# Rework of the tensor engine's wait bookkeeping for turns and pair selection, and of the final layer and output path

A Trainium2 kernel in raw Bass, reviewed for correctness before it was run.

## The reference

~~~python
import numpy as np
import jax
import jax.numpy as jnp
def _softmax(x, axis=-1):
    return jax.nn.softmax(x, axis=axis)
def _gelu(x):
    return jax.nn.gelu(x, approximate=True)
def _silu(x):
    return jax.nn.silu(x)
def _sigmoid(x):
    return jax.nn.sigmoid(x)
def _layernorm(x, axis=-1, eps=1e-05):
    m = jnp.mean(x, axis=axis, keepdims=True)
    v = jnp.var(x, axis=axis, keepdims=True)
    return (x - m) / jnp.sqrt(v + eps)
def _scatter_add(tgt, idx, src, axis=0):
    return tgt.at[idx].add(src)
def _segment_sum(src, seg, n):
    return jax.ops.segment_sum(src, seg, n)
kernel_name = 'mk_dlrm_tower_d1_rec_r8_59fab8'
def setup_inputs(seed: int=0):
    np.random.seed(seed)
    _w = jnp.asarray
    def _rec_inputs():
        import jax
        import jax.numpy as jnp
        _tk = jax.random.key(seed)
        dense_ctx = jax.random.normal(jax.random.fold_in(_tk, 190), (512, 16), jnp.float32)
        ids = jnp.stack([jax.random.randint(jax.random.fold_in(_tk, 200 + f), (512,), 0, v, jnp.int32) for f, v in enumerate([1250, 12500, 1250, 1250, 1000, 1000, 125000, 12500, 1250, 125000, 1250, 1000, 12500, 1000, 1000, 12500, 1000, 125000, 1250, 1000, 12500, 1250, 1000, 1250, 1000, 1250, 1000, 1250, 1000, 12500, 1250, 1000, 1250, 12500, 1250, 1250, 1000, 1000, 1000])], axis=1)
        tbl_0 = 0.05 * jax.random.normal(jax.random.fold_in(_tk, 500 + 0), (1250, 64), jnp.float32)
        tbl_1 = 0.05 * jax.random.normal(jax.random.fold_in(_tk, 500 + 1), (12500, 64), jnp.float32)
        tbl_2 = 0.05 * jax.random.normal(jax.random.fold_in(_tk, 500 + 2), (1250, 64), jnp.float32)
        tbl_3 = 0.05 * jax.random.normal(jax.random.fold_in(_tk, 500 + 3), (1250, 64), jnp.float32)
        tbl_4 = 0.05 * jax.random.normal(jax.random.fold_in(_tk, 500 + 4), (1000, 64), jnp.float32)
        tbl_5 = 0.05 * jax.random.normal(jax.random.fold_in(_tk, 500 + 5), (1000, 64), jnp.float32)
        tbl_6 = 0.05 * jax.random.normal(jax.random.fold_in(_tk, 500 + 6), (125000, 64), jnp.float32)
        tbl_7 = 0.05 * jax.random.normal(jax.random.fold_in(_tk, 500 + 7), (12500, 64), jnp.float32)
        tbl_8 = 0.05 * jax.random.normal(jax.random.fold_in(_tk, 500 + 8), (1250, 64), jnp.float32)
        tbl_9 = 0.05 * jax.random.normal(jax.random.fold_in(_tk, 500 + 9), (125000, 64), jnp.float32)
        tbl_10 = 0.05 * jax.random.normal(jax.random.fold_in(_tk, 500 + 10), (1250, 64), jnp.float32)
        tbl_11 = 0.05 * jax.random.normal(jax.random.fold_in(_tk, 500 + 11), (1000, 64), jnp.float32)
        tbl_12 = 0.05 * jax.random.normal(jax.random.fold_in(_tk, 500 + 12), (12500, 64), jnp.float32)
        tbl_13 = 0.05 * jax.random.normal(jax.random.fold_in(_tk, 500 + 13), (1000, 64), jnp.float32)
        tbl_14 = 0.05 * jax.random.normal(jax.random.fold_in(_tk, 500 + 14), (1000, 64), jnp.float32)
        tbl_15 = 0.05 * jax.random.normal(jax.random.fold_in(_tk, 500 + 15), (12500, 64), jnp.float32)
        tbl_16 = 0.05 * jax.random.normal(jax.random.fold_in(_tk, 500 + 16), (1000, 64), jnp.float32)
        tbl_17 = 0.05 * jax.random.normal(jax.random.fold_in(_tk, 500 + 17), (125000, 64), jnp.float32)
        tbl_18 = 0.05 * jax.random.normal(jax.random.fold_in(_tk, 500 + 18), (1250, 64), jnp.float32)
        tbl_19 = 0.05 * jax.random.normal(jax.random.fold_in(_tk, 500 + 19), (1000, 64), jnp.float32)
        tbl_20 = 0.05 * jax.random.normal(jax.random.fold_in(_tk, 500 + 20), (12500, 64), jnp.float32)
        tbl_21 = 0.05 * jax.random.normal(jax.random.fold_in(_tk, 500 + 21), (1250, 64), jnp.float32)
        tbl_22 = 0.05 * jax.random.normal(jax.random.fold_in(_tk, 500 + 22), (1000, 64), jnp.float32)
        tbl_23 = 0.05 * jax.random.normal(jax.random.fold_in(_tk, 500 + 23), (1250, 64), jnp.float32)
        tbl_24 = 0.05 * jax.random.normal(jax.random.fold_in(_tk, 500 + 24), (1000, 64), jnp.float32)
        tbl_25 = 0.05 * jax.random.normal(jax.random.fold_in(_tk, 500 + 25), (1250, 64), jnp.float32)
        tbl_26 = 0.05 * jax.random.normal(jax.random.fold_in(_tk, 500 + 26), (1000, 64), jnp.float32)
        tbl_27 = 0.05 * jax.random.normal(jax.random.fold_in(_tk, 500 + 27), (1250, 64), jnp.float32)
        tbl_28 = 0.05 * jax.random.normal(jax.random.fold_in(_tk, 500 + 28), (1000, 64), jnp.float32)
        tbl_29 = 0.05 * jax.random.normal(jax.random.fold_in(_tk, 500 + 29), (12500, 64), jnp.float32)
        tbl_30 = 0.05 * jax.random.normal(jax.random.fold_in(_tk, 500 + 30), (1250, 64), jnp.float32)
        tbl_31 = 0.05 * jax.random.normal(jax.random.fold_in(_tk, 500 + 31), (1000, 64), jnp.float32)
        tbl_32 = 0.05 * jax.random.normal(jax.random.fold_in(_tk, 500 + 32), (1250, 64), jnp.float32)
        tbl_33 = 0.05 * jax.random.normal(jax.random.fold_in(_tk, 500 + 33), (12500, 64), jnp.float32)
        tbl_34 = 0.05 * jax.random.normal(jax.random.fold_in(_tk, 500 + 34), (1250, 64), jnp.float32)
        tbl_35 = 0.05 * jax.random.normal(jax.random.fold_in(_tk, 500 + 35), (1250, 64), jnp.float32)
        tbl_36 = 0.05 * jax.random.normal(jax.random.fold_in(_tk, 500 + 36), (1000, 64), jnp.float32)
        tbl_37 = 0.05 * jax.random.normal(jax.random.fold_in(_tk, 500 + 37), (1000, 64), jnp.float32)
        tbl_38 = 0.05 * jax.random.normal(jax.random.fold_in(_tk, 500 + 38), (1000, 64), jnp.float32)
        _rk = jax.random.fold_in(_tk, 7)
        W_top1 = 0.0363456 * jax.random.normal(jax.random.fold_in(_tk, 801), (757, 512), jnp.float32)
        W_top2 = 0.0441942 * jax.random.normal(jax.random.fold_in(_tk, 802), (512, 256), jnp.float32)
        W_top3 = 0.0625 * jax.random.normal(jax.random.fold_in(_tk, 803), (256, 1), jnp.float32)
        b_top1 = jnp.zeros((512,), jnp.float32)
        b_top2 = jnp.zeros((256,), jnp.float32)
        return (dense_ctx, ids, tbl_0, tbl_1, tbl_2, tbl_3, tbl_4, tbl_5, tbl_6, tbl_7, tbl_8, tbl_9, tbl_10, tbl_11, tbl_12, tbl_13, tbl_14, tbl_15, tbl_16, tbl_17, tbl_18, tbl_19, tbl_20, tbl_21, tbl_22, tbl_23, tbl_24, tbl_25, tbl_26, tbl_27, tbl_28, tbl_29, tbl_30, tbl_31, tbl_32, tbl_33, tbl_34, tbl_35, tbl_36, tbl_37, tbl_38, W_top1, b_top1, W_top2, b_top2, W_top3)
    dense_ctx, ids, tbl_0, tbl_1, tbl_2, tbl_3, tbl_4, tbl_5, tbl_6, tbl_7, tbl_8, tbl_9, tbl_10, tbl_11, tbl_12, tbl_13, tbl_14, tbl_15, tbl_16, tbl_17, tbl_18, tbl_19, tbl_20, tbl_21, tbl_22, tbl_23, tbl_24, tbl_25, tbl_26, tbl_27, tbl_28, tbl_29, tbl_30, tbl_31, tbl_32, tbl_33, tbl_34, tbl_35, tbl_36, tbl_37, tbl_38, W_top1, b_top1, W_top2, b_top2, W_top3 = _rec_inputs()
    def _L0_rec_setup():
        import jax, jax.numpy as jnp
        import numpy as np
        NUM_FIELDS = 39
        _ROW, _COL = np.triu_indices(NUM_FIELDS, k=1)
        key = jax.random.key(seed)
        x = jax.random.normal(key, (2048, NUM_FIELDS, 64), dtype=jnp.float32)
        return {'x': x}
    _L0_rec_all = _L0_rec_setup()
    _L0_rec_in = {k: v for k, v in _L0_rec_all.items() if k in ()}
    del _L0_rec_all
    return {'dense_ctx': dense_ctx, 'ids': ids, 'tbl_0': tbl_0, 'tbl_1': tbl_1, 'tbl_2': tbl_2, 'tbl_3': tbl_3, 'tbl_4': tbl_4, 'tbl_5': tbl_5, 'tbl_6': tbl_6, 'tbl_7': tbl_7, 'tbl_8': tbl_8, 'tbl_9': tbl_9, 'tbl_10': tbl_10, 'tbl_11': tbl_11, 'tbl_12': tbl_12, 'tbl_13': tbl_13, 'tbl_14': tbl_14, 'tbl_15': tbl_15, 'tbl_16': tbl_16, 'tbl_17': tbl_17, 'tbl_18': tbl_18, 'tbl_19': tbl_19, 'tbl_20': tbl_20, 'tbl_21': tbl_21, 'tbl_22': tbl_22, 'tbl_23': tbl_23, 'tbl_24': tbl_24, 'tbl_25': tbl_25, 'tbl_26': tbl_26, 'tbl_27': tbl_27, 'tbl_28': tbl_28, 'tbl_29': tbl_29, 'tbl_30': tbl_30, 'tbl_31': tbl_31, 'tbl_32': tbl_32, 'tbl_33': tbl_33, 'tbl_34': tbl_34, 'tbl_35': tbl_35, 'tbl_36': tbl_36, 'tbl_37': tbl_37, 'tbl_38': tbl_38, 'W_top1': W_top1, 'b_top1': b_top1, 'W_top2': W_top2, 'b_top2': b_top2, 'W_top3': W_top3}
def reference(dense_ctx, ids, tbl_0, tbl_1, tbl_2, tbl_3, tbl_4, tbl_5, tbl_6, tbl_7, tbl_8, tbl_9, tbl_10, tbl_11, tbl_12, tbl_13, tbl_14, tbl_15, tbl_16, tbl_17, tbl_18, tbl_19, tbl_20, tbl_21, tbl_22, tbl_23, tbl_24, tbl_25, tbl_26, tbl_27, tbl_28, tbl_29, tbl_30, tbl_31, tbl_32, tbl_33, tbl_34, tbl_35, tbl_36, tbl_37, tbl_38, W_top1, b_top1, W_top2, b_top2, W_top3):
    import jax
    import jax.numpy as jnp
    def _L0_rec_ref(x):
        import jax, jax.numpy as jnp
        import numpy as np
        NUM_FIELDS = 39
        _ROW, _COL = np.triu_indices(NUM_FIELDS, k=1)
        s = jnp.sum(x, axis=-1)
        return s[:, _ROW] * s[:, _COL]
    e = jnp.stack([tbl_0[ids[:, 0]], tbl_1[ids[:, 1]], tbl_2[ids[:, 2]], tbl_3[ids[:, 3]], tbl_4[ids[:, 4]], tbl_5[ids[:, 5]], tbl_6[ids[:, 6]], tbl_7[ids[:, 7]], tbl_8[ids[:, 8]], tbl_9[ids[:, 9]], tbl_10[ids[:, 10]], tbl_11[ids[:, 11]], tbl_12[ids[:, 12]], tbl_13[ids[:, 13]], tbl_14[ids[:, 14]], tbl_15[ids[:, 15]], tbl_16[ids[:, 16]], tbl_17[ids[:, 17]], tbl_18[ids[:, 18]], tbl_19[ids[:, 19]], tbl_20[ids[:, 20]], tbl_21[ids[:, 21]], tbl_22[ids[:, 22]], tbl_23[ids[:, 23]], tbl_24[ids[:, 24]], tbl_25[ids[:, 25]], tbl_26[ids[:, 26]], tbl_27[ids[:, 27]], tbl_28[ids[:, 28]], tbl_29[ids[:, 29]], tbl_30[ids[:, 30]], tbl_31[ids[:, 31]], tbl_32[ids[:, 32]], tbl_33[ids[:, 33]], tbl_34[ids[:, 34]], tbl_35[ids[:, 35]], tbl_36[ids[:, 36]], tbl_37[ids[:, 37]], tbl_38[ids[:, 38]]], axis=1)
    z = _L0_rec_ref(e)
    z = z.reshape(z.shape[0], -1)
    h = jnp.concatenate([z, dense_ctx], axis=1)
    h = jnp.maximum(h @ W_top1 + b_top1, 0.0)
    h = jnp.maximum(h @ W_top2 + b_top2, 0.0)
    y = h @ W_top3
    return y
_drawn_inputs = setup_inputs
def setup_inputs(seed=0):
    import zlib
    import numpy as np
    out = dict(_drawn_inputs(seed))
    spreads = {'b_top1': (0.0, 0.1), 'b_top2': (0.0, 0.1)}
    factors = {}
    for name, (base, spread) in spreads.items():
        noise = np.random.default_rng([zlib.crc32(name.encode()), seed]).standard_normal(out[name].shape)
        drawn = base * np.exp(spread * noise) if base else spread * noise
        out[name] = jnp.asarray(drawn.astype(out[name].dtype))
    for name, factor in factors.items():
        out[name] = (out[name] * factor).astype(out[name].dtype)
    return out
~~~

## The kernel before

This version passed the check below.

~~~python
from contextlib import ExitStack
import numpy as np
import concourse.bass as bass
from concourse import mybir
P = 128
BATCH, NUM_FIELDS, DIM, DENSE = 512, 39, 64, 16
HIDDEN1, HIDDEN2 = 512, 256
TILES = BATCH // P
SPLIT = 3
SET = 32
BLOCKS = {0: 10, 1: 98, 2: 10, 3: 10, 4: 8, 5: 8, 6: 977, 7: 98, 8: 10, 9: 977, 10: 10, 11: 8, 12: 98,
          13: 8, 14: 8, 15: 98, 16: 8, 17: 977, 18: 10, 19: 8, 20: 98, 21: 10, 22: 8, 23: 10, 24: 8,
          25: 10, 26: 8, 27: 10, 28: 8, 29: 98, 30: 10, 31: 8, 32: 10, 33: 98, 34: 10, 35: 10, 36: 8,
          37: 8, 38: 8}
WIDE, NARROW = 10, 8
SMALL = [f for f in range(NUM_FIELDS) if BLOCKS[f] == NARROW] + [f for f in range(NUM_FIELDS) if BLOCKS[f] == WIDE]
LARGE = [f for f in range(NUM_FIELDS) if BLOCKS[f] > WIDE]
NS, NL = len(SMALL), len(LARGE)
GROUPS = [(0, 5, NARROW), (5, 5, NARROW), (10, 5, NARROW), (15, 4, WIDE), (19, 4, WIDE), (23, 3, WIDE), (26, 3, WIDE)]
FIRST_BLOCK = [sum(n * b for _, n, b in GROUPS[:g]) for g in range(len(GROUPS) + 1)]
ALL_BLOCKS = FIRST_BLOCK[-1]
SET_START = [0, 10, 19, NS]
PLACE = {}
for _i, _f in enumerate(SMALL):
    _s = max(s for s in range(3) if SET_START[s] <= _i)
    PLACE[_f] = SET * _s + SPLIT * (_i - SET_START[_s])
for _i, _f in enumerate(LARGE):
    PLACE[_f] = SET * 3 + SPLIT * _i
CHUNK_PAIRS = [105, 128, 128, 128, 128, 124]
CHUNK_ROWS = [CHUNK_PAIRS[0] + DENSE + 1] + CHUNK_PAIRS[1:]
CHUNKS = len(CHUNK_PAIRS)
def chunks_of_pairs():
    small = {f: n for n, f in enumerate(SMALL)}
    late = [GROUPS[g][0] for g in (3, 4, 5, 6)]
    both_small, one_large = [[] for _ in range(5)], [[] for _ in range(5)]
    for i in range(NUM_FIELDS):
        for j in range(i + 1, NUM_FIELDS):
            stage = sum(max(small.get(i, -1), small.get(j, -1)) >= n for n in late)
            (both_small if i in small and j in small else one_large)[stage].append((i, j))
    middle = both_small[1] + both_small[2]
    queue = (both_small[0] + middle[:128] + one_large[0] + one_large[1] + one_large[2] + middle[128:]
             + both_small[3] + one_large[3] + both_small[4] + one_large[4])
    assert len(queue) == sum(CHUNK_PAIRS) == NUM_FIELDS * (NUM_FIELDS - 1) // 2
    return [queue[sum(CHUNK_PAIRS[:c]):sum(CHUNK_PAIRS[:c + 1])] for c in range(CHUNKS)]
QUADS = -(-NS // 2)
HALF_SUMMED, HALF_WIDTH = {1: (3, 5), 2: (3, 5), 3: (2, 4), 4: (0, 1)}, 8
ACT_SUMMED = {4: [3], 5: [0], 6: [0]}
STEPS = [((0,), 0, 4), ((2,), 0, 2), ((1,), 0, 2), ((1,), 2, 4), ((3,), 0, 2), ((2, 3), 2, 3), ((4,), 0, 3),
         ((5,), 0, 3), ((2, 3, 4, 5), 3, 4)]
SELECTOR = {c: 1 + 2 * n for n, c in enumerate(dict.fromkeys(c for chunks, _, _ in STEPS for c in chunks))}
FIRST_SELECTORS = 5
TURNS = [(0, 64, 0, 4), (96, 128, 0, 2), (0, 96, 0, 4), (96, 128, 2, 3), (64, 96, 0, 4), (64, 96, 0, 4),
         (96, 128, 3, 4)]
def build(nc, ids, tables, large, consts, selectors, quad_w, w1, w2, dense_t, out):
    fp32, bf16, i32 = mybir.dt.float32, mybir.dt.bfloat16, mybir.dt.int32
    ALU, ACT, AX = mybir.AluOpType, mybir.ActivationFunctionType, mybir.AxisListType
    with ExitStack() as ctx:
        def sb(name, shape, dt):
            return ctx.enter_context(nc.sbuf_tensor(name, shape, dt))
        def sem(name):
            return ctx.enter_context(nc.semaphore(name))
        n_ids = TILES * NS
        ids_sb = sb("ids_sb", [P, TILES * NL + 2 * n_ids], i32)
        gather_ids = ids_sb[:, 0:TILES * NL]
        block_ids = ids_sb[:, TILES * NL:TILES * NL + n_ids]
        flat_ids = ids_sb[:, TILES * NL + n_ids:]
        block_of = sb("block_of", [P, n_ids], i32)
        row_of = sb("row_of", [P, n_ids], i32)
        row_sq = sb("row_sq", [P, n_ids], i32)
        row_sq_digit = sb("row_sq_digit", [P, 2, n_ids], i32)
        digits = sb("digits", [P, 3, n_ids], bf16)
        query = sb("query", [3, NS * BATCH], bf16)
        quad_w_sb = sb("quad_w_sb", [3, P], bf16)
        consts_sb = sb("consts_sb", [P, 1 + WIDE + 4 + P], fp32)
        one_minus_sq = consts_sb[:, 0:1]
        block_iota = consts_sb[:, 1:1 + WIDE]
        b2_sb = consts_sb[:, 1 + WIDE:3 + WIDE]
        w3_sb = consts_sb[:, 3 + WIDE:5 + WIDE]
        ident_f = consts_sb[:, 5 + WIDE:]
        sel_sb = sb("sel_sb", [P, 2 * CHUNKS + 1, P], bf16)
        ident = sel_sb[:, 0, :]
        tables_sb = sb("tables_sb", [P, ALL_BLOCKS, DIM], fp32)
        gathered = sb("gathered", [P, TILES, NL, DIM], fp32)
        row_sums = sb("row_sums", [P, ALL_BLOCKS], fp32)
        row_rest = sb("row_rest", [P, ALL_BLOCKS], fp32)
        row_parts = sb("row_parts", [P, SPLIT * ALL_BLOCKS], bf16)
        large_sums = sb("large_sums", [P, TILES, NL], fp32)
        large_rest = sb("large_rest", [P, TILES, NL], fp32)
        onehot = sb("onehot", [P, NS, BATCH], bf16)
        mask = sb("mask", [P, TILES * ALL_BLOCKS], bf16)
        masked = sb("masked", [P, 2, 512], fp32)
        parts = sb("parts", [P, TILES, P], bf16)
        parts_t = sb("parts_t", [P, BATCH], bf16)
        zeros = sb("zeros", [P, 512], bf16)
        left = sb("left", [P, 2, 512], fp32)
        z = sb("z", [P, CHUNKS, BATCH], fp32)
        w1_sb = sb("w1_sb", [P, CHUNKS, HIDDEN1], fp32)
        w2_sb = sb("w2_sb", [P, HIDDEN1 // P, HIDDEN2], fp32)
        h1 = sb("h1", [P, HIDDEN1 // P, BATCH], fp32)
        h2 = sb("h2", [P, HIDDEN2 // P, BATCH], fp32)
        warm = sb("warm", [P, 1], fp32)
        y_columns = sb("y_columns", [P, TILES], fp32)
        y = sb("y", [TILES, P], fp32)
        h1_ps = ctx.enter_context(nc.psum_tensor("h1_ps", [P, HIDDEN1 // P, 512], fp32))
        pair_ps = ctx.enter_context(nc.psum_tensor("pair_ps", [P, 2, 512], fp32))
        look_ps = ctx.enter_context(nc.psum_tensor("look_ps", [P, 512], fp32))
        turn_ps = ctx.enter_context(nc.psum_tensor("turn_ps", [P, 512], fp32))
        turn_bf = turn_ps[:, :].bitcast(bf16)
        def half_blocks(g):
            return [FIRST_BLOCK[g] + f * GROUPS[g][2] for f in HALF_SUMMED[g]]
        def half_ps(g):
            a, b = half_blocks(g)
            bank = h1_ps[:, 3, :] if g == 4 else pair_ps[:, g % 2, :]
            return bank[:, 0:(b - a) * HALF_WIDTH].rearrange("p (c w) -> p c w", w=HALF_WIDTH)
        def quad_banks(u):
            return h1_ps[:, 2 * (u % 2):2 * (u % 2) + 2, :]
        h2_ps = [look_ps, turn_ps]
        y_ps = h1_ps[:, 0, 0:TILES]
        y_turned_ps = h1_ps[0:TILES, 1, 0:P]
        ids_loaded = sem("ids_loaded")
        consts_loaded = sem("consts_loaded")
        quad_w_loaded = sem("quad_w_loaded")
        sel_loaded = [sem(f"sel_loaded_{n}") for n in range(2)]
        tables_loaded = [[sem(f"tables_loaded_{g}_{half}") for half in range(2)] for g in range(len(GROUPS))]
        w1_loaded = [sem(f"w1_loaded_{c}") for c in range(CHUNKS)]
        w2_loaded = sem("w2_loaded")
        dense_loaded = sem("dense_loaded")
        query_loaded = sem("query_loaded")
        rows_gathered = [sem(f"rows_gathered_{t}") for t in range(TILES)]
        out_stored = sem("out_stored")
        warmup_ready = sem("warmup_ready")
        zeros_set = sem("zeros_set")
        dve_steps = sem("dve_steps")
        digits_ready = sem("digits_ready")
        quads_ready = sem("quads_ready")
        half_summed = sem("half_summed")
        rows_summed = sem("rows_summed")
        rows_summed_act = sem("rows_summed_act")
        onehots_ready = sem("onehots_ready")
        row_parts_ready = sem("row_parts_ready")
        lookups_ready = sem("lookups_ready")
        lookups_masked = sem("lookups_masked")
        small_parts_ready = sem("small_parts_ready")
        large_parts_ready = sem("large_parts_ready")
        turned = sem("turned")
        parts_t_ready = sem("parts_t_ready")
        pairs_selected = sem("pairs_selected")
        left_copied = sem("left_copied")
        z_ready = sem("z_ready")
        layer1_done = sem("layer1_done")
        h1_ready = [sem(f"h1_ready_{m}") for m in range(HIDDEN1 // P)]
        layer2_done = sem("layer2_done")
        h2_ready = [sem(f"h2_ready_{m}") for m in range(HIDDEN2 // P)]
        layer3_done = sem("layer3_done")
        y_columns_ready = sem("y_columns_ready")
        y_turned = sem("y_turned")
        y_ready = sem("y_ready")
        block = ctx.enter_context(nc.Block())
        @block.sync
        def _(sp):
            sp.dma_start(ids_sb[:, :], ids).then_inc(ids_loaded, 16)
            issued = []
            def load(dst, src, loaded):
                if len(issued) >= 3:
                    sp.wait_ge(issued[-3], 16)
                sp.dma_start(dst, src).then_inc(loaded, 16)
                issued.append(loaded)
            def load_tables(g):
                (_, count, blocks), a = GROUPS[g], FIRST_BLOCK[g]
                middle = a + count // 2 * blocks
                for n, part in enumerate((slice(a, middle), slice(middle, FIRST_BLOCK[g + 1]))):
                    load(tables_sb[:, part, :], tables[:, part, :], tables_loaded[g][n])
            def load_w1(c):
                load(w1_sb[:, c, :], w1[:, c, :], w1_loaded[c])
            load_tables(0)
            sp.wait_ge(digits_ready, 1)
            for k in range(3):
                sp.dma_start(query[k:k + 1, :].rearrange("k (p n) -> k p n", p=P), digits[:, k, :])\
                  .then_inc(query_loaded, 16)
            load_tables(1)
            load_tables(2)
            load_tables(3)
            load(sel_sb[:, 0:FIRST_SELECTORS, :], selectors[:, 0:FIRST_SELECTORS, :], sel_loaded[0])
            load(z[CHUNK_PAIRS[0]:CHUNK_ROWS[0], 0, :], dense_t, dense_loaded)
            load_w1(0)
            load_tables(4)
            load(sel_sb[:, FIRST_SELECTORS:, :], selectors[:, FIRST_SELECTORS:, :], sel_loaded[1])
            load_w1(2)
            load_tables(5)
            load_w1(1)
            load_tables(6)
            for c in range(3, CHUNKS):
                load_w1(c)
            load(w2_sb[:, :, :], w2, w2_loaded)
            sp.wait_ge(y_ready, 1)
            sp.dma_start(out.rearrange("(t p) a -> t (p a)", p=P), y[:, :]).then_inc(out_stored, 16)
            sp.wait_ge(out_stored, 16)
        @block.gpsimd
        def _(pool):
            pool.memset(zeros[:, :], 0.0).then_inc(warmup_ready, 1)
            pool.memset(parts[:, :, :], 0.0).then_inc(zeros_set, 1)
            pool.memset(parts_t[:, :], 0.0).then_inc(zeros_set, 1)
            pool.wait_ge(ids_loaded, 16)
            for t in range(TILES):
                for n in range(NL):
                    k = t * NL + n
                    pool.indirect_dma_start(
                        out=gathered[:, t, n, :], out_offset=None, in_=large[n],
                        in_offset=bass.IndirectOffsetOnAxis(ap=gather_ids[:, k:k + 1], axis=0))\
                        .then_inc(rows_gathered[t], 16)
        @block.scalar
        def _(act):
            act.dma_start(consts_sb[:, :], consts).then_inc(consts_loaded, 16)
            act.dma_start(quad_w_sb[:, :], quad_w).then_inc(quad_w_loaded, 16)
            act.wait_ge(consts_loaded, 16)
            nc.scalar.activation(warm[:, :], one_minus_sq, ACT.Relu)
            def make_onehots(first, end):
                for u in range(first, end):
                    fields = min(2, NS - 2 * u)
                    act.wait_ge(quads_ready, u + 1)
                    nc.scalar.activation(onehot[:, 2 * u:2 * u + fields, :], quad_banks(u)[:, 0:fields, :], ACT.Relu,
                                         bias=one_minus_sq).then_inc(onehots_ready, 1)
            def sum_field_rows(g, f):
                _, count, blocks = GROUPS[g]
                act.wait_ge(tables_loaded[g][f >= count // 2], 16)
                for c in range(FIRST_BLOCK[g] + f * blocks, FIRST_BLOCK[g] + (f + 1) * blocks):
                    last = nc.scalar.activation(tables_sb[:, c, :], tables_sb[:, c, :], ACT.Copy,
                                                accum_out=row_sums[:, c:c + 1])
                last.then_inc(rows_summed_act, 1)
            def copy_turn(n):
                c0, c1, t0, t1 = TURNS[n]
                act.wait_ge(turned, n + 1)
                if n == 0:
                    act.wait_ge(zeros_set, 2)
                nc.scalar.activation(parts_t[c0:c1, t0 * P:t1 * P], turn_bf[c0:c1, t0 * P:t1 * P],
                                     ACT.Copy)\
                  .then_inc(parts_t_ready, 1)
            def copy_left(n):
                chunks, t0, t1 = STEPS[n]
                width = len(chunks) * (t1 - t0) * P
                act.wait_ge(pairs_selected, n + 1)
                if n >= 2:
                    act.wait_ge(z_ready, n - 1)
                nc.scalar.activation(left[:, n % 2, 0:width], pair_ps[:, 0, 0:width], ACT.Copy)\
                  .then_inc(left_copied, 1)
            def relu1(m):
                act.wait_ge(layer1_done, m + 1)
                nc.scalar.activation(h1[:, m, :], h1_ps[:, m, :], ACT.Relu).then_inc(h1_ready[m], 1)
            make_onehots(0, 14)
            copy_turn(0)
            make_onehots(14, QUADS)
            copy_left(0)
            sum_field_rows(4, 3)
            copy_turn(1)
            copy_left(1)
            sum_field_rows(5, 0)
            copy_turn(2)
            copy_left(2)
            copy_left(3)
            sum_field_rows(6, 0)
            copy_left(4)
            copy_turn(3)
            copy_left(5)
            copy_turn(4)
            copy_left(6)
            copy_turn(5)
            copy_left(7)
            copy_turn(6)
            copy_left(8)
            relu1(0)
            relu1(2)
            act.wait_ge(layer2_done, 1)
            nc.scalar.activation(h2[:, 0, :], h2_ps[0][:, :], ACT.Relu, bias=b2_sb[:, 0:1]).then_inc(h2_ready[0], 1)
        @block.tensor
        def _(pe):
            def quads(first, end, between=lambda u: keep_warm(2)):
                for u in range(first, end):
                    if u >= 2:
                        pe.wait_ge(onehots_ready, u - 1)
                    for f in range(2 * u, min(2 * u + 2, NS)):
                        last = nc.tensor.matmul(quad_banks(u)[:, f % 2, :], quad_w_sb[:, :],
                                                query[:, f * BATCH:(f + 1) * BATCH], start=True, stop=True)
                    last.then_inc(quads_ready, 1)
                    between(u)
            def half_sum(g, part=0, of=1):
                a, b = half_blocks(g)
                products = DIM // HALF_WIDTH
                if part == 0:
                    pe.wait_ge(tables_loaded[g][HALF_SUMMED[g][0] >= GROUPS[g][1] // 2], 16)
                    if g == 3:
                        pe.wait_ge(rows_summed, 1)
                for k in range(part * products // of, (part + 1) * products // of):
                    last = nc.tensor.matmul(half_ps(g), ident_f,
                                            tables_sb[:, a:b, k * HALF_WIDTH:(k + 1) * HALF_WIDTH],
                                            start=(k == 0), stop=(k == products - 1))
                if part == of - 1:
                    last.then_inc(half_summed, 1)
            def keep_warm(n, bank=turn_ps):
                for _ in range(n):
                    nc.tensor.matmul(bank[:, :], zeros[:, 0:P], zeros[:, :], start=True, stop=True)
            def lookups(g):
                first, count, blocks = GROUPS[g]
                n = SPLIT * blocks
                pe.wait_ge(row_parts_ready, g + 1)
                pe.wait_ge(onehots_ready, (first + count + 1) // 2)
                if g >= 1:
                    pe.wait_ge(lookups_masked, g)
                for t in range(TILES):
                    for f in range(count):
                        at = (t * count + f) * n
                        src = SPLIT * FIRST_BLOCK[g] + f * n
                        last = nc.tensor.matmul(look_ps[:, at:at + n], onehot[:, first + f, t * P:(t + 1) * P],
                                                row_parts[:, src:src + n], start=True, stop=True)
                last.then_inc(lookups_ready, 1)
            def turn(n):
                c0, c1, t0, t1 = TURNS[n]
                for t in range(t0, t1):
                    last = nc.tensor.transpose(turn_bf[c0:c1, t * P:(t + 1) * P], parts[:, t, c0:c1], ident)
                last.then_inc(turned, 1)
            def select(n):
                chunks, t0, t1 = STEPS[n]
                w = (t1 - t0) * P
                rows = {0: 64, 2: 96}.get(n, P)
                if n >= 1:
                    pe.wait_ge(z_ready, n)
                for side in range(2):
                    for i, c in enumerate(chunks):
                        last = nc.tensor.matmul(pair_ps[:, side, i * w:(i + 1) * w], sel_sb[0:rows, SELECTOR[c] + side, :],
                                                parts_t[0:rows, t0 * P:t1 * P], start=True, stop=True)
                last.then_inc(pairs_selected, 1)
            def layer1(n, between=lambda i: None):
                chunks, t0, t1 = STEPS[n]
                last_step = n == len(STEPS) - 1
                pe.wait_ge(z_ready, n + 1)
                for c in chunks:
                    pe.wait_ge(w1_loaded[c], 16)
                order = [(c, m) for c in chunks for m in range(HIDDEN1 // P)]
                if last_step:
                    order.sort(key=lambda cm: cm[1])
                for i, (c, m) in enumerate(order):
                    rows = CHUNK_ROWS[c]
                    last = nc.tensor.matmul(h1_ps[:, m, t0 * P:t1 * P], w1_sb[0:rows, c, m * P:(m + 1) * P],
                                            z[0:rows, c, t0 * P:t1 * P], start=(n == 0), stop=(c == CHUNKS - 1),
                                            skip_group_check=True)
                    if last_step and c == CHUNKS - 1:
                        last.then_inc(layer1_done, 1)
                    between(i)
            def layer2():
                for k in range(HIDDEN1 // P):
                    pe.wait_ge(h1_ready[k], 1)
                    for m in range(HIDDEN2 // P):
                        last = nc.tensor.matmul(h2_ps[m][:, :], w2_sb[:, k, m * P:(m + 1) * P], h1[:, k, :],
                                                start=(k == 0), stop=(k == HIDDEN1 // P - 1))
                        if k == HIDDEN1 // P - 1:
                            last.then_inc(layer2_done, 1)
            def layer3():
                for k in range(HIDDEN2 // P):
                    pe.wait_ge(h2_ready[k], 1)
                for t in range(TILES):
                    for k in range(HIDDEN2 // P):
                        last = nc.tensor.matmul(y_ps[:, t:t + 1], h2[:, k, t * P:(t + 1) * P], w3_sb[:, k:k + 1],
                                                start=(k == 0), stop=(k == HIDDEN2 // P - 1))
                last.then_inc(layer3_done, 1)
                pe.wait_ge(y_columns_ready, 1)
                nc.tensor.matmul(y_turned_ps, y_columns[:, :], ident_f, start=True, stop=True).then_inc(y_turned, 1)
            pe.wait_ge(warmup_ready, 1)
            keep_warm(20)
            pe.wait_ge(quad_w_loaded, 16)
            pe.wait_ge(query_loaded, 3 * 16)
            quads(0, 4)
            lookups(0)
            quads(4, 6, lambda u: half_sum(1, u - 4, 2))
            quads(6, 8)
            lookups(1)
            quads(8, 10, lambda u: half_sum(2, u - 8, 2))
            quads(10, 12, lambda u: half_sum(3, u - 10, 4))
            lookups(2)
            quads(12, 14, lambda u: half_sum(3, u - 10, 4))
            pe.wait_ge(sel_loaded[0], 16)
            pe.wait_ge(small_parts_ready, 3)
            turn(0)
            quads(14, QUADS, lambda u: None)
            pe.wait_ge(rows_summed, 3)
            pe.wait_ge(parts_t_ready, 1)
            select(0)
            lookups(3)
            pe.wait_ge(onehots_ready, QUADS)
            half_sum(4)
            pe.wait_ge(dense_loaded, 16)
            def pairs_of_early_tiles(i):
                if i == 1:
                    pe.wait_ge(large_parts_ready, 2)
                    turn(1)
                if i == 2:
                    pe.wait_ge(parts_t_ready, 2)
                    select(1)
                    pe.wait_ge(rows_summed, 4)
            layer1(0, pairs_of_early_tiles)
            lookups(4)
            layer1(1, lambda i: i == 2 and (pe.wait_ge(small_parts_ready, 5), turn(2)))
            pe.wait_ge(parts_t_ready, 3)
            pe.wait_ge(sel_loaded[1], 16)
            select(2)
            keep_warm(4)
            select(3)
            layer1(2, lambda i: (i == 1 and lookups(5), i == 3 and select(4)))
            layer1(3, lambda i: i == 2 and (pe.wait_ge(large_parts_ready, 3), turn(3)))
            pe.wait_ge(parts_t_ready, 4)
            select(5)
            layer1(4, lambda i: (i == 1 and (pe.wait_ge(small_parts_ready, 6), turn(4)), i == 3 and lookups(6)))
            pe.wait_ge(parts_t_ready, 5)
            select(6)
            layer1(5, lambda i: i == 4 and (pe.wait_ge(small_parts_ready, 7), turn(5)))
            pe.wait_ge(parts_t_ready, 6)
            select(7)
            layer1(6, lambda i: i == 1 and (pe.wait_ge(large_parts_ready, 4), turn(6)))
            pe.wait_ge(parts_t_ready, 7)
            select(8)
            layer1(7)
            layer1(8)
            pe.wait_ge(w2_loaded, 16)
            layer2()
            layer3()
        @block.vector
        def _(dve):
            chain = [0]
            def link(instruction):
                chain[0] += 1
                instruction.then_inc(dve_steps, 1)
                dve.wait_ge(dve_steps, chain[0])
            def split(total, rest, hi, mid, lo, done, between=(lambda: None, lambda: None)):
                nc.vector.tensor_copy(hi, total).then_inc(dve_steps, 1)
                chain[0] += 1
                after_hi = chain[0]
                between[0]()
                dve.wait_ge(dve_steps, after_hi)
                nc.vector.tensor_tensor(rest, total, hi, ALU.subtract).then_inc(dve_steps, 1)
                chain[0] += 1
                after_rest = chain[0]
                between[1]()
                dve.wait_ge(dve_steps, after_rest)
                link(nc.vector.tensor_copy(mid, rest))
                nc.vector.tensor_tensor(lo, rest, mid, ALU.subtract).then_inc(done, 1)
            def sum_rows(g, half):
                _, count, blocks = GROUPS[g]
                mine = [f for f in ((range(count // 2), range(count // 2, count))[half])
                        if f not in ACT_SUMMED.get(g, []) and f not in range(*HALF_SUMMED.get(g, (0, 0)))]
                first, end = FIRST_BLOCK[g] + mine[0] * blocks, FIRST_BLOCK[g] + (mine[-1] + 1) * blocks
                dve.wait_ge(tables_loaded[g][half], 16)
                nc.vector.tensor_reduce(row_sums[:, first:end], tables_sb[:, first:end, :], op=ALU.add, axis=AX.X)\
                  .then_inc(dve_steps, 1)
                chain[0] += 1
            def sum_halves(g):
                a, b = half_blocks(g)
                dve.wait_ge(half_summed, g)
                nc.vector.tensor_reduce(row_sums[:, a:b], half_ps(g), op=ALU.add, axis=AX.X)\
                  .then_inc(rows_summed, 1)
                dve.wait_ge(rows_summed, g)
            def split_rows(g, between=(lambda: None, lambda: None)):
                _, count, blocks = GROUPS[g]
                a, b = FIRST_BLOCK[g], FIRST_BLOCK[g + 1]
                dve.wait_ge(dve_steps, chain[0])
                if g in ACT_SUMMED:
                    dve.wait_ge(rows_summed_act, sum(len(fs) for h, fs in ACT_SUMMED.items() if h <= g))
                by_part = row_parts[:, SPLIT * a:SPLIT * b].rearrange("p (f s c) -> p f s c", s=SPLIT, c=blocks)
                split(row_sums[:, a:b].rearrange("p (f c) -> p f c", c=blocks),
                      row_rest[:, a:b].rearrange("p (f c) -> p f c", c=blocks),
                      by_part[:, :, 0, :], by_part[:, :, 1, :], by_part[:, :, 2, :], row_parts_ready, between)
            def keep_block(g):
                _, count, blocks = GROUPS[g]
                n = TILES * count
                keep = mask[:, TILES * FIRST_BLOCK[g]:TILES * FIRST_BLOCK[g + 1]].rearrange("p (n c) -> p n c", c=blocks)
                dve.wait_ge(lookups_ready, g + 1)
                nc.vector.tensor_tensor(
                    masked[:, g % 2, 0:n * SPLIT * blocks].rearrange("p (n s c) -> p n s c", s=SPLIT, c=blocks),
                    look_ps[:, 0:n * SPLIT * blocks].rearrange("p (n s c) -> p n s c", s=SPLIT, c=blocks),
                    keep.unsqueeze(2).to_broadcast([P, n, SPLIT, blocks]), ALU.mult).then_inc(lookups_masked, 1)
            def sum_blocks(g):
                first, count, blocks = GROUPS[g]
                place = PLACE[SMALL[first]]
                dve.wait_ge(lookups_masked, g + 1)
                if g in (3, 5, 6):
                    dve.wait_ge(turned, {3: 1, 5: 3, 6: 5}[g])
                with nc.allow_low_precision(reason="a sum of one bfloat16 value and zeros is exact"):
                    nc.vector.tensor_reduce(
                        parts[:, :, place:place + SPLIT * count],
                        masked[:, g % 2, 0:TILES * count * SPLIT * blocks]
                        .rearrange("p (t m c) -> p t m c", t=TILES, c=blocks),
                        op=ALU.add, axis=AX.X).then_inc(small_parts_ready, 1)
            def large_parts(t):
                dve.wait_ge(rows_gathered[t], NL * 16)
                link(nc.vector.tensor_reduce(large_sums[:, t, :], gathered[:, t, :, :], op=ALU.add, axis=AX.X))
                by_part = parts[:, t, 3 * SET:3 * SET + SPLIT * NL].rearrange("p (f s) -> p f s", s=SPLIT)
                split(large_sums[:, t, :], large_rest[:, t, :], by_part[:, :, 0], by_part[:, :, 1], by_part[:, :, 2],
                      large_parts_ready)
            def multiply_pairs(n):
                chunks, t0, t1 = STEPS[n]
                w = (t1 - t0) * P
                rows = min(CHUNK_PAIRS[c] for c in chunks) if len(chunks) == 1 else P
                cols = slice(0, len(chunks) * w)
                dve.wait_ge(left_copied, n + 1)
                nc.vector.tensor_tensor(
                    z[0:rows, chunks[0]:chunks[0] + len(chunks), t0 * P:t1 * P],
                    pair_ps[0:rows, 1, cols].rearrange("p (c w) -> p c w", w=w),
                    left[0:rows, n % 2, cols].rearrange("p (c w) -> p c w", w=w), ALU.mult).then_inc(z_ready, 1)
            def relu1(m):
                dve.wait_ge(layer1_done, m + 1)
                nc.vector.tensor_scalar(h1[:, m, :], h1_ps[:, m, :], 0.0, None, ALU.max).then_inc(h1_ready[m], 1)
            dve.wait_ge(ids_loaded, 16)
            link(nc.vector.tensor_scalar(row_of[:, :], flat_ids, P - 1, None, ALU.bitwise_and))
            nc.vector.tensor_copy(digits[:, 2, :], row_of[:, :])
            link(nc.vector.tensor_tensor(row_sq[:, :], row_of[:, :], row_of[:, :], ALU.mult))
            nc.vector.tensor_scalar(row_sq_digit[:, 0, :], row_sq[:, :], 7, None, ALU.logical_shift_right)
            link(nc.vector.tensor_scalar(row_sq_digit[:, 1, :], row_sq[:, :], P - 1, None, ALU.bitwise_and))
            nc.vector.tensor_copy(digits[:, 0:2, :], row_sq_digit[:, :, :]).then_inc(digits_ready, 1)
            link(nc.vector.tensor_scalar(block_of[:, :], block_ids, 7, None, ALU.logical_shift_right))
            dve.wait_ge(consts_loaded, 16)
            for g0, g1 in ((0, 3), (3, len(GROUPS))):
                a, b, blocks = GROUPS[g0][0], GROUPS[g1 - 1][0] + GROUPS[g1 - 1][1], GROUPS[g0][2]
                n = TILES * (b - a)
                at = TILES * FIRST_BLOCK[g0]
                link(nc.vector.tensor_tensor(
                    mask[:, at:at + n * blocks].rearrange("p (n c) -> p n c", c=blocks),
                    block_of[:, TILES * a:TILES * b].unsqueeze(2).to_broadcast([P, n, blocks]),
                    block_iota[:, 0:blocks].unsqueeze(1).to_broadcast([P, n, blocks]), ALU.is_equal))
            dve.wait_ge(zeros_set, 2)
            sum_rows(0, 0)
            sum_rows(0, 1)
            split_rows(0)
            sum_rows(1, 0)
            sum_rows(1, 1)
            keep_block(0)
            sum_blocks(0)
            sum_rows(2, 0)
            sum_halves(1)
            split_rows(1)
            sum_rows(2, 1)
            keep_block(1)
            sum_blocks(1)
            sum_rows(3, 0)
            sum_halves(2)
            split_rows(2)
            large_parts(0)
            keep_block(2)
            sum_blocks(2)
            sum_halves(3)
            split_rows(3)
            sum_rows(4, 0)
            keep_block(3)
            multiply_pairs(0)
            sum_blocks(3)
            large_parts(1)
            sum_halves(4)
            sum_rows(4, 1)
            split_rows(4)
            multiply_pairs(1)
            keep_block(4)
            sum_blocks(4)
            sum_rows(5, 1)
            split_rows(5)
            multiply_pairs(2)
            large_parts(2)
            multiply_pairs(3)
            keep_block(5)
            sum_blocks(5)
            multiply_pairs(4)
            sum_rows(6, 1)
            multiply_pairs(5)
            split_rows(6)
            keep_block(6)
            sum_blocks(6)
            multiply_pairs(6)
            large_parts(3)
            multiply_pairs(7)
            multiply_pairs(8)
            relu1(1)
            relu1(3)
            dve.wait_ge(layer2_done, 2)
            nc.vector.tensor_scalar(h2[:, 1, :], h2_ps[1][:, :], b2_sb[:, 1:2], 0.0, ALU.add, ALU.max)\
              .then_inc(h2_ready[1], 1)
            dve.wait_ge(layer3_done, 1)
            nc.vector.tensor_copy(y_columns[:, :], y_ps).then_inc(y_columns_ready, 1)
            dve.wait_ge(y_turned, 1)
            nc.vector.tensor_copy(y[:, :], y_turned_ps).then_inc(y_ready, 1)
def kernel(**inputs):
    import ml_dtypes
    import concourse.bacc as bacc
    from concourse.bass_utils import run_bass_kernel_spmd
    a = {k: np.asarray(v) for k, v in inputs.items()}
    for f in range(NUM_FIELDS):
        assert -(-a[f"tbl_{f}"].shape[0] // P) == BLOCKS[f]
    ids = a["ids"]
    by_tile = ids.reshape(TILES, P, NUM_FIELDS).transpose(1, 0, 2)
    ids_all = np.concatenate(
        [by_tile[:, :, LARGE].reshape(P, -1)]
        + [by_tile[:, :, SMALL[s:s + n]].reshape(P, -1) for s, n, _ in GROUPS]
        + [np.ascontiguousarray(ids[:, SMALL].T).reshape(P, -1)], axis=1)
    def blocked(f):
        rows = a[f"tbl_{f}"]
        padded = np.zeros((BLOCKS[f] * P, DIM), rows.dtype)
        padded[:rows.shape[0]] = rows
        return padded.reshape(BLOCKS[f], P, DIM).transpose(1, 0, 2)
    tables = np.concatenate([blocked(f) for f in SMALL], axis=1)
    chunks = chunks_of_pairs()
    number = {}
    for i in range(NUM_FIELDS):
        for j in range(i + 1, NUM_FIELDS):
            number[i, j] = len(number)
    w1 = np.zeros((P, CHUNKS, HIDDEN1), np.float32)
    selectors = np.zeros((P, 2 * CHUNKS + 1, P), ml_dtypes.bfloat16)
    for c, pairs in enumerate(chunks):
        w1[:len(pairs), c] = a["W_top1"][[number[p] for p in pairs]]
        for r, pair in enumerate(pairs):
            for side in range(2):
                selectors[PLACE[pair[side]]:PLACE[pair[side]] + SPLIT, SELECTOR[c] + side, r] = 1
    selectors[:, 0] = np.eye(P)
    w1[CHUNK_PAIRS[0]:CHUNK_ROWS[0] - 1, 0] = a["W_top1"][len(number):]
    w1[CHUNK_ROWS[0] - 1, 0] = a["b_top1"]
    dense_t = np.concatenate([a["dense_ctx"].T, np.ones((1, BATCH), np.float32)])
    w2 = a["W_top2"].reshape(HIDDEN1 // P, P, HIDDEN2).transpose(1, 0, 2)
    q = np.arange(P)
    consts = np.concatenate([(1 - q * q)[:, None], np.tile(np.arange(WIDE), (P, 1)),
                             a["b_top2"].reshape(-1, P).T, a["W_top3"].reshape(-1, P).T, np.eye(P)],
                            axis=1).astype(np.float32)
    quad_w = np.stack([np.full(P, -128), np.full(P, -1), 2 * q]).astype(ml_dtypes.bfloat16)
    arrays = {"ids": ids_all, "tables": tables}
    arrays.update({f"large_{f}": a[f"tbl_{f}"] for f in LARGE})
    arrays.update(consts=consts, selectors=selectors, quad_w=quad_w, w1=w1, w2=w2, dense_t=dense_t)
    arrays = {k: np.ascontiguousarray(v) for k, v in arrays.items()}
    nc = bacc.Bacc("TRN2", target_bir_lowering=False, num_devices=1)
    ap = {k: nc.dram_tensor(k, v.shape, mybir.dt.from_np(v.dtype), kind="ExternalInput").ap()
          for k, v in arrays.items()}
    out = nc.dram_tensor("out", (BATCH, 1), mybir.dt.float32, kind="ExternalOutput").ap()
    build(nc, ap["ids"], ap["tables"], [ap[f"large_{f}"] for f in LARGE], ap["consts"], ap["selectors"],
          ap["quad_w"], ap["w1"], ap["w2"], ap["dense_t"], out)
    result = run_bass_kernel_spmd(nc, [arrays], core_ids=[0])
    return result.results[0]["out"]
~~~

## The change

The waits that guard each transpose and each pair selection move out of the long issue sequence and into `turn` and `select`, driven by extended `TURNS` entries and a new `STEP_TURNS` table. Work placed between first-layer matmuls becomes a dictionary from matmul index to action. The last layer now keeps the `W_top3` column stationary and streams `h2`. The result therefore arrives as one row in two PSUM banks, ScalarE and VectorE each evacuate one half, and the extra transpose through the tensor engine disappears.

~~~diff
--- before.py
+++ after.py
@@ -46,12 +46,14 @@
 HALF_SUMMED, HALF_WIDTH = {1: (3, 5), 2: (3, 5), 3: (2, 4), 4: (0, 1)}, 8
 ACT_SUMMED = {4: [3], 5: [0], 6: [0]}
 STEPS = [((0,), 0, 4), ((2,), 0, 2), ((1,), 0, 2), ((1,), 2, 4), ((3,), 0, 2), ((2, 3), 2, 3), ((4,), 0, 3),
          ((5,), 0, 3), ((2, 3, 4, 5), 3, 4)]
+STEP_TURNS = [1, 2, 3, 3, 3, 4, 5, 6, 7]
 SELECTOR = {c: 1 + 2 * n for n, c in enumerate(dict.fromkeys(c for chunks, _, _ in STEPS for c in chunks))}
 FIRST_SELECTORS = 5
-TURNS = [(0, 64, 0, 4), (96, 128, 0, 2), (0, 96, 0, 4), (96, 128, 2, 3), (64, 96, 0, 4), (64, 96, 0, 4),
-         (96, 128, 3, 4)]
+HALVES = 2
+TURNS = [(0, 64, 0, 4, 3, 0), (96, 128, 0, 2, 0, 2), (0, 96, 0, 4, 5, 0), (96, 128, 2, 3, 0, 3),
+         (64, 96, 0, 4, 6, 0), (64, 96, 0, 4, 7, 0), (96, 128, 3, 4, 0, 4)]
 def build(nc, ids, tables, large, consts, selectors, quad_w, w1, w2, dense_t, out):
     fp32, bf16, i32 = mybir.dt.float32, mybir.dt.bfloat16, mybir.dt.int32
     ALU, ACT, AX = mybir.AluOpType, mybir.ActivationFunctionType, mybir.AxisListType
     with ExitStack() as ctx:
@@ -98,10 +100,9 @@
         w2_sb = sb("w2_sb", [P, HIDDEN1 // P, HIDDEN2], fp32)
         h1 = sb("h1", [P, HIDDEN1 // P, BATCH], fp32)
         h2 = sb("h2", [P, HIDDEN2 // P, BATCH], fp32)
         warm = sb("warm", [P, 1], fp32)
-        y_columns = sb("y_columns", [P, TILES], fp32)
-        y = sb("y", [TILES, P], fp32)
+        y = sb("y", [1, BATCH], fp32)
         h1_ps = ctx.enter_context(nc.psum_tensor("h1_ps", [P, HIDDEN1 // P, 512], fp32))
         pair_ps = ctx.enter_context(nc.psum_tensor("pair_ps", [P, 2, 512], fp32))
         look_ps = ctx.enter_context(nc.psum_tensor("look_ps", [P, 512], fp32))
         turn_ps = ctx.enter_context(nc.psum_tensor("turn_ps", [P, 512], fp32))
@@ -114,10 +115,9 @@
             return bank[:, 0:(b - a) * HALF_WIDTH].rearrange("p (c w) -> p c w", w=HALF_WIDTH)
         def quad_banks(u):
             return h1_ps[:, 2 * (u % 2):2 * (u % 2) + 2, :]
         h2_ps = [look_ps, turn_ps]
-        y_ps = h1_ps[:, 0, 0:TILES]
-        y_turned_ps = h1_ps[0:TILES, 1, 0:P]
+        y_ps = h1_ps[0:1, 0:HALVES, 0:BATCH // HALVES]
         ids_loaded = sem("ids_loaded")
         consts_loaded = sem("consts_loaded")
         quad_w_loaded = sem("quad_w_loaded")
         sel_loaded = [sem(f"sel_loaded_{n}") for n in range(2)]
@@ -151,10 +151,8 @@
         h1_ready = [sem(f"h1_ready_{m}") for m in range(HIDDEN1 // P)]
         layer2_done = sem("layer2_done")
         h2_ready = [sem(f"h2_ready_{m}") for m in range(HIDDEN2 // P)]
         layer3_done = sem("layer3_done")
-        y_columns_ready = sem("y_columns_ready")
-        y_turned = sem("y_turned")
         y_ready = sem("y_ready")
         block = ctx.enter_context(nc.Block())
         @block.sync
         def _(sp):
@@ -191,10 +189,10 @@
             load_tables(6)
             for c in range(3, CHUNKS):
                 load_w1(c)
             load(w2_sb[:, :, :], w2, w2_loaded)
-            sp.wait_ge(y_ready, 1)
-            sp.dma_start(out.rearrange("(t p) a -> t (p a)", p=P), y[:, :]).then_inc(out_stored, 16)
+            sp.wait_ge(y_ready, 2)
+            sp.dma_start(out.rearrange("b a -> a b"), y[:, :]).then_inc(out_stored, 16)
             sp.wait_ge(out_stored, 16)
         @block.gpsimd
         def _(pool):
             pool.memset(zeros[:, :], 0.0).then_inc(warmup_ready, 1)
@@ -227,9 +225,9 @@
                     last = nc.scalar.activation(tables_sb[:, c, :], tables_sb[:, c, :], ACT.Copy,
                                                 accum_out=row_sums[:, c:c + 1])
                 last.then_inc(rows_summed_act, 1)
             def copy_turn(n):
-                c0, c1, t0, t1 = TURNS[n]
+                c0, c1, t0, t1, _, _ = TURNS[n]
                 act.wait_ge(turned, n + 1)
                 if n == 0:
                     act.wait_ge(zeros_set, 2)
                 nc.scalar.activation(parts_t[c0:c1, t0 * P:t1 * P], turn_bf[c0:c1, t0 * P:t1 * P],
@@ -270,8 +268,10 @@
             relu1(0)
             relu1(2)
             act.wait_ge(layer2_done, 1)
             nc.scalar.activation(h2[:, 0, :], h2_ps[0][:, :], ACT.Relu, bias=b2_sb[:, 0:1]).then_inc(h2_ready[0], 1)
+            act.wait_ge(layer3_done, 1)
+            nc.scalar.activation(y[:, 0:BATCH // HALVES], y_ps[:, 0, :], ACT.Copy).then_inc(y_ready, 1)
         @block.tensor
         def _(pe):
             def quads(first, end, between=lambda u: keep_warm(2)):
                 for u in range(first, end):
@@ -312,24 +312,31 @@
                         last = nc.tensor.matmul(look_ps[:, at:at + n], onehot[:, first + f, t * P:(t + 1) * P],
                                                 row_parts[:, src:src + n], start=True, stop=True)
                 last.then_inc(lookups_ready, 1)
             def turn(n):
-                c0, c1, t0, t1 = TURNS[n]
+                c0, c1, t0, t1, groups, tiles = TURNS[n]
+                if groups:
+                    pe.wait_ge(small_parts_ready, groups)
+                if tiles:
+                    pe.wait_ge(large_parts_ready, tiles)
                 for t in range(t0, t1):
                     last = nc.tensor.transpose(turn_bf[c0:c1, t * P:(t + 1) * P], parts[:, t, c0:c1], ident)
                 last.then_inc(turned, 1)
             def select(n):
                 chunks, t0, t1 = STEPS[n]
                 w = (t1 - t0) * P
-                rows = {0: 64, 2: 96}.get(n, P)
+                rows = {0: 64, 1: 96}.get(chunks[0], P)
+                pe.wait_ge(parts_t_ready, STEP_TURNS[n])
                 if n >= 1:
                     pe.wait_ge(z_ready, n)
+                if n == 2:
+                    pe.wait_ge(sel_loaded[1], 16)
                 for side in range(2):
                     for i, c in enumerate(chunks):
                         last = nc.tensor.matmul(pair_ps[:, side, i * w:(i + 1) * w], sel_sb[0:rows, SELECTOR[c] + side, :],
                                                 parts_t[0:rows, t0 * P:t1 * P], start=True, stop=True)
                 last.then_inc(pairs_selected, 1)
-            def layer1(n, between=lambda i: None):
+            def layer1(n, ahead={}):
                 chunks, t0, t1 = STEPS[n]
                 last_step = n == len(STEPS) - 1
                 pe.wait_ge(z_ready, n + 1)
                 for c in chunks:
@@ -337,15 +344,18 @@
                 order = [(c, m) for c in chunks for m in range(HIDDEN1 // P)]
                 if last_step:
                     order.sort(key=lambda cm: cm[1])
                 for i, (c, m) in enumerate(order):
+                    if n == 0 and m == 3:
+                        pe.wait_ge(rows_summed, 4)
                     rows = CHUNK_ROWS[c]
                     last = nc.tensor.matmul(h1_ps[:, m, t0 * P:t1 * P], w1_sb[0:rows, c, m * P:(m + 1) * P],
                                             z[0:rows, c, t0 * P:t1 * P], start=(n == 0), stop=(c == CHUNKS - 1),
                                             skip_group_check=True)
                     if last_step and c == CHUNKS - 1:
                         last.then_inc(layer1_done, 1)
-                    between(i)
+                    if i in ahead:
+                        ahead[i]()
             def layer2():
                 for k in range(HIDDEN1 // P):
                     pe.wait_ge(h1_ready[k], 1)
                     for m in range(HIDDEN2 // P):
@@ -353,17 +363,17 @@
                                                 start=(k == 0), stop=(k == HIDDEN1 // P - 1))
                         if k == HIDDEN1 // P - 1:
                             last.then_inc(layer2_done, 1)
             def layer3():
+                width = BATCH // HALVES
                 for k in range(HIDDEN2 // P):
                     pe.wait_ge(h2_ready[k], 1)
-                for t in range(TILES):
-                    for k in range(HIDDEN2 // P):
-                        last = nc.tensor.matmul(y_ps[:, t:t + 1], h2[:, k, t * P:(t + 1) * P], w3_sb[:, k:k + 1],
+                    for half in range(HALVES):
+                        last = nc.tensor.matmul(y_ps[:, half, :], w3_sb[:, k:k + 1],
+                                                h2[:, k, half * width:(half + 1) * width],
                                                 start=(k == 0), stop=(k == HIDDEN2 // P - 1))
-                last.then_inc(layer3_done, 1)
-                pe.wait_ge(y_columns_ready, 1)
-                nc.tensor.matmul(y_turned_ps, y_columns[:, :], ident_f, start=True, stop=True).then_inc(y_turned, 1)
+                        if k == HIDDEN2 // P - 1:
+                            last.then_inc(layer3_done, 1)
             pe.wait_ge(warmup_ready, 1)
             keep_warm(20)
             pe.wait_ge(quad_w_loaded, 16)
             pe.wait_ge(query_loaded, 3 * 16)
@@ -376,46 +386,30 @@
             quads(10, 12, lambda u: half_sum(3, u - 10, 4))
             lookups(2)
             quads(12, 14, lambda u: half_sum(3, u - 10, 4))
             pe.wait_ge(sel_loaded[0], 16)
-            pe.wait_ge(small_parts_ready, 3)
             turn(0)
             quads(14, QUADS, lambda u: None)
             pe.wait_ge(rows_summed, 3)
-            pe.wait_ge(parts_t_ready, 1)
             select(0)
             lookups(3)
             pe.wait_ge(onehots_ready, QUADS)
             half_sum(4)
             pe.wait_ge(dense_loaded, 16)
-            def pairs_of_early_tiles(i):
-                if i == 1:
-                    pe.wait_ge(large_parts_ready, 2)
-                    turn(1)
-                if i == 2:
-                    pe.wait_ge(parts_t_ready, 2)
-                    select(1)
-                    pe.wait_ge(rows_summed, 4)
-            layer1(0, pairs_of_early_tiles)
+            layer1(0, {1: lambda: turn(1), 2: lambda: select(1)})
             lookups(4)
-            layer1(1, lambda i: i == 2 and (pe.wait_ge(small_parts_ready, 5), turn(2)))
-            pe.wait_ge(parts_t_ready, 3)
-            pe.wait_ge(sel_loaded[1], 16)
+            layer1(1, {2: lambda: turn(2)})
             select(2)
             keep_warm(4)
             select(3)
-            layer1(2, lambda i: (i == 1 and lookups(5), i == 3 and select(4)))
-            layer1(3, lambda i: i == 2 and (pe.wait_ge(large_parts_ready, 3), turn(3)))
-            pe.wait_ge(parts_t_ready, 4)
+            layer1(2, {1: lambda: lookups(5), 3: lambda: select(4)})
+            layer1(3, {2: lambda: turn(3)})
             select(5)
-            layer1(4, lambda i: (i == 1 and (pe.wait_ge(small_parts_ready, 6), turn(4)), i == 3 and lookups(6)))
-            pe.wait_ge(parts_t_ready, 5)
+            layer1(4, {1: lambda: turn(4), 3: lambda: lookups(6)})
             select(6)
-            layer1(5, lambda i: i == 4 and (pe.wait_ge(small_parts_ready, 7), turn(5)))
-            pe.wait_ge(parts_t_ready, 6)
+            layer1(5, {4: lambda: turn(5)})
             select(7)
-            layer1(6, lambda i: i == 1 and (pe.wait_ge(large_parts_ready, 4), turn(6)))
-            pe.wait_ge(parts_t_ready, 7)
+            layer1(6, {1: lambda: turn(6)})
             select(8)
             layer1(7)
             layer1(8)
             pe.wait_ge(w2_loaded, 16)
@@ -577,12 +571,10 @@
             relu1(3)
             dve.wait_ge(layer2_done, 2)
             nc.vector.tensor_scalar(h2[:, 1, :], h2_ps[1][:, :], b2_sb[:, 1:2], 0.0, ALU.add, ALU.max)\
               .then_inc(h2_ready[1], 1)
-            dve.wait_ge(layer3_done, 1)
-            nc.vector.tensor_copy(y_columns[:, :], y_ps).then_inc(y_columns_ready, 1)
-            dve.wait_ge(y_turned, 1)
-            nc.vector.tensor_copy(y[:, :], y_turned_ps).then_inc(y_ready, 1)
+            dve.wait_ge(layer3_done, 2)
+            nc.vector.tensor_copy(y[:, BATCH // HALVES:], y_ps[:, 1, :]).then_inc(y_ready, 1)
 def kernel(**inputs):
     import ml_dtypes
     import concourse.bacc as bacc
     from concourse.bass_utils import run_bass_kernel_spmd
~~~

## The check

The check is the build for the chip, then a run in the instruction-level simulator with its race detector on. The run must end, and the outputs must be finite and agree with the reference within bounds. The ways it can end:

A. it passes
B. a data race: two accesses to the same memory (SBUF, PSUM or DRAM) that nothing orders, a PSUM bank conflict among them
C. a semaphore race: a wait that different increments can meet, or an increment or clear that is not ordered with a wait and can change what the wait sees
D. deadlock or hang: instructions wait on each other for ever, whether the build finds the cycle, the simulator stops, or the run times out
E. NaN or inf turns up in an output or on the way
F. wrong values: finite, but they differ from the reference by more than the check allows
G. a read of memory that was never written or still holds another tile's data, or an access out of bounds
H. the build refuses the kernel: no space, an operand or instruction that the hardware rules do not allow, or a check of the builder such as low-precision accumulation
I. the chip stops the program with an error

## The review, before the run

**Last layer, most rewritten.** `y_ps = h1_ps[0:1, 0:HALVES, 0:BATCH // HALVES]` is partition 0, columns 0–255 of banks 0 and 1. The last earlier readers of those banks are ScalarE `relu1(0)` and VectorE `relu1(1)`. `layer2` waits on all four `h1_ready[k]` before `layer3` starts, so overwriting is ordered.

Each bank gets start at k=0 and accumulates at k=1. The two open groups sit in different banks, so neither start clears the other's written bits. `layer2` already interleaves two banks this way. Every column of banks 0 and 1 had its first-layer group stopped: chunk 5 covers tiles 0–2 in step 7 and tile 3 in step 8.

`w3_sb[:, k:k+1]` is [128, 1] and `h2[:, k, ...]` is [128, 256], giving [1, 256]. The old code ran a stationary operand only 4 columns wide in fp32 (`y_columns`), so a narrow one is not new.

The `h2_ready[k]` wait moved inside the k loop. It still precedes the matmuls that read `h2[:, k]`.

**Evacuation.** `layer3_done` gets 1 after bank 0 is final and 2 after bank 1, both from in-order matmuls. ScalarE waits for 1 and reads bank 0 while the tensor engine may still write bank 1. VectorE waits for 2 and reads bank 1. The Trainium skill's "PSUM — Partial Sum Buffer" forbids two engines in one bank and quadrant at once; these are always different banks. The two writes to `y` cover columns 0–255 and 256–511.

**`y_ready`.** ScalarE and VectorE each add 1, and the only wait is `sp.wait_ge(y_ready, 2)`. The total is 2, so both increments are needed and the order does not matter. This is the only newly shared semaphore.

**Output DMA.** `out.rearrange("b a -> a b")` turns (512, 1) into [1, 512] with unit step. Column b of `h2` is batch row b, and `w3_sb[p, k]` is `W_top3[k*128+p]`, matching the `h2` layout.

**Turn waits.** Old waits for turns 0–6 were small 3, large 2, small 5, large 3, small 6, small 7, large 4. The new tuples hold (3,0), (0,2), (5,0), (0,3), (6,0), (7,0), (0,4). They are identical.

**Select waits.** Old `parts_t_ready` values in force were 1, 2, 3, 3, 3, 4, 5, 6, 7, equal to `STEP_TURNS`. `sel_loaded[1]` is still waited on at step 2, before chunk 1's selectors (index 5 and 6, beyond `FIRST_SELECTORS`).

**Selection rows.** `{0: 64, 1: 96}.get(chunks[0], P)` is now keyed by chunk. Only step 3 changes, from 128 to 96 rows. Chunk 1 is `middle[:128]`: stages 1 and 2 hold 66 + 82 = 148 both-small pairs, and the first 105 pairs fill chunk 0 exactly. Its fields have small index at most 22, so the highest place is 64 + 3·3 + 2 = 75. Selector rows 96–127 are zero for chunk 1, so dropping them changes nothing. Multi-chunk steps start with chunk 2 and keep 128.

**First-layer interleaving.** All `ahead` indices match the old lambdas. The `rows_summed >= 4` wait, which protects bank 3 from `half_sum(4)`'s reader, now stands before the m=3 matmul of step 0. It still follows `select(1)`, so the issue order is unchanged and no new wait cycle appears.

**Space.** `y` grows to 2048 bytes per partition and `y_columns` goes. The SBUF sum is about 204.8 thousand bytes, against roughly 208 KiB usable (the Trainium skill's "SBUF — State Buffer"). PSUM still uses exactly 8 banks.

**Leftovers.** No reference to `y_columns`, `y_turned` or their semaphores remains. `copy_turn` unpacks six fields. `ident_f` is still used by `half_sum`. The arithmetic stays fp32.

The place that deserves the least trust is the two-engine `y_ready` count together with the one-row output. Both close on the counts above.

Chances: A 94%, B 1%, C 1.5%, D 0.5%, E 0.3%, F 0.7%, G 0.5%, H 1.3%, I 0.2%.

Forecast: A

## The result

The version passed the check.

## Which parts matter

Each of these was run through the same check:

- the change without its part at lines 155 to 231 (from `y_columns_ready = sem("y_columns_ready")`) of the kernel before: was refused by the build ("ValueError: too many values to unpack (expected 4) /   line 628, in kernel: build(nc, ap["ids"], ap["tables"], [ap[f"large_{f}"] for f in LARGE], ap["consts"], ap["selectors"], /   line 211, in build: @block.scalar")

## Why

**Final layer.** `layer3` issues k=0 for both halves, then k=1 for both, so two accumulation groups are open at once. They are safe because `y_ps = h1_ps[0:1, 0:HALVES, 0:BATCH // HALVES]` puts the halves in banks 0 and 1. All 512 fp32 results would have fitted in one bank, and that would be a natural slip. There the start of half 1 would clear the written bits of half 0, and the k=1 matmul of half 0 would overwrite its k=0 sum. ScalarE would also read the bank that the tensor engine still writes. This slip was not run.

The banks are free by then. `relu1(0)` and `relu1(1)` have read them, and `layer2` waits on every `h1_ready[k]` before `layer3` starts.

**Evacuation.** `layer3_done` rises to 1 when half 0 ends and to 2 when half 1 ends. Both increments come from the tensor engine in order, so each wait has one meaning. ScalarE waits for 1 and reads bank 0; `dve.wait_ge(layer3_done, 2)` guards bank 1. A VectorE wait for 1 could read bank 1 before its k=1 matmul lands (not run).

**Output.** ScalarE and VectorE each add 1 to `y_ready`, and the store waits with `sp.wait_ge(y_ready, 2)`. A wait left at 1 would let the DMA read a half not yet written (not run). `y` is one row, batch row b in column b, and `out.rearrange("b a -> a b")` has the same shape.

**Waits moved into `turn` and `select`.** The last two fields of `TURNS` reproduce the old waits: small 3, large 2, small 5, large 3, small 6, small 7, large 4. `STEP_TURNS` reproduces 1, 2, 3, 3, 3, 4, 5, 6, 7.

The `pe.wait_ge(parts_t_ready, STEP_TURNS[n])` line does a second job. All turns share `turn_ps`, and `turn` itself has no wait for the previous ScalarE copy.
- `select(0)` waits for 1 before `turn(1)`.
- `select(1)` waits for 2 before `turn(2)`.
- `select(2)` waits for 3 before `keep_warm(4)`, which writes the same bank.
- `select(5)`, `select(6)` and `select(7)` wait for 4, 5 and 6 before turns 4, 5 and 6.
- `select(8)` waits for 7 before `layer2` uses `turn_ps` as `h2_ps[1]`.

An entry one too low, say 4 at step 6, would let `turn(5)` write partitions 64 to 95 of the bank while ScalarE still copies the same partitions for turn 4 (not run).

**Selection rows.** Step 3 drops from 128 rows to 96. Chunk 1 holds pairs of small fields with index at most 22, whose last place is 64 + 3·3 + 2 = 75. Selector rows 96 to 127 are zero there, so the sums are unchanged.

**Bank 3.** The wait `rows_summed` 4 now stands before the m=3 matmul of step 0. It still follows `select(1)` and precedes the overwrite of the bank that `sum_halves(4)` reads.

**What the runs decide.** The whole change passed. Without the part at lines 155 to 231 the build stopped with "too many values to unpack (expected 4)". The `TURNS` entries have six fields, and the old `c0, c1, t0, t1 = TURNS[n]` in `copy_turn` takes four. That shows `copy_turn` had to change with the table.

The same part holds the store and its wait, but the build never got as far as a simulation. So the runs do not settle which single wait is needed; that rests on the code.

## On a chip

No run shown was on a chip. By the Trainium skill's "PSUM — Partial Sum Buffer", two engines in one bank and quadrant at once raise an error on silicon, while written-bit mistakes give wrong numbers without one; the separate banks and the waits avoid both by the code. Timing, including that of a one-column fp32 stationary operand, is left open.

## The review in hindsight

The forecast was right. What decided it was listing the old and new values side by side: the seven turn waits, the nine values of `STEP_TURNS`, and the two `y_ready` increments against the wait of 2. It also worked out why 96 rows suffice for chunk 1, the one place where the values read by a selection really changed.

"`copy_turn` unpacks six fields" turned out to name a necessary piece: the run without that part failed on exactly this unpacking.

There is one real gap. The review only compared the old and new values of `parts_t_ready`. It never said that this wait, besides guarding the data that `select` reads, frees `turn_ps` for the next `turn`, for `keep_warm(4)` and for `layer2`. Because the values and the order were unchanged, the conclusion held. A lower value would have broken the data of its step as well, except at steps 3 and 4, where `select(2)` has already waited for 3; but had `keep_warm(4)` moved ahead of `select(2)`, comparing the values alone would have missed a bank conflict.

## What to carry to other kernels

When waits move from an issue sequence into helpers and tables, list the old and new value in force at each call and compare them. For each moved wait, ask also which buffer it frees, since one wait may guard both a read and the reuse of a PSUM bank. When a table entry gains fields, check every place on every engine that unpacks it. When two accumulation groups that each use start are open together or two engines evacuate a result at once, check that each has its own bank (or its own quadrants of one), and that the waits before the result is used cover both increments.
